# A change to a kernel

A Trainium2 kernel in raw Bass. Each change is traced through the code before it is run; then its result is given, and at the end why.

## The kernel

This version passes the check below. Parts that the changes do not touch are left out, as marked.

~~~python
from contextlib import ExitStack
import concourse.bass as bass
from concourse import mybir
F32 = mybir.dt.float32
BF16 = mybir.dt.bfloat16
I32 = mybir.dt.int32
ALU = mybir.AluOpType
ACT = mybir.ActivationFunctionType
AX = mybir.AxisListType
P = 128
T = 8192
NT = T // P
NB = 32
E = 8
C = 128
HID = 512
SL = 256
NX0 = 2 * T // SL + E - 1
NX1 = 2 * T // SL
CAP = 2048
# ... lines 21 to 33 stand in the diff
    v = ap.unsqueeze(axis)
    shape = list(v.shape)
    shape[axis] = n
    return v.to_broadcast(shape)
def route_step(u):
# ... lines 39 to 42 left out
    return {10: 1, 11: 1, 16: 1, 22: 1, 28: 1}.get(u, 1 if 29 <= u < 60 else 0)
def scatter_steps():
    steps, n = {}, 0
    for u in range(35, NU):
        for _ in range((1, 1, 2, 1, 0, 0)[u % 6]):
            if n < 2 * NT:
                steps.setdefault(u, []).append((n // 2, n % 2))
                n += 1
    while n < 2 * NT:
        steps.setdefault(NU, []).append((n // 2, n % 2))
# ... lines 53 to 56 left out
def pair_of(u):
    if u >= 3 and (u - 3) % 2 == 0 and (u - 3) // 2 < 3 * NB:
        q = (u - 3) // 2
        return q, (0, 1) if q % 3 == 1 else (0, 1, 2, 3)
    if u >= 4 and (u - 4) % 2 == 0 and ((u - 4) // 2) % 3 == 1 and (u - 4) // 2 < 3 * NB:
        return (u - 4) // 2, (2, 3)
# ... lines 63 to 76 stand in the diff
class Order:
    def __init__(self, engine, sem):
        self.engine, self.sem, self.n = engine, sem, 0
    def mark(self, instruction):
        instruction.then_inc(self.sem, 1)
        self.n += 1
        return self.n
    def wait(self, n=None):
        self.engine.wait_ge(self.sem, self.n if n is None else n)
class Sems:
    pass
class Mem:
    pass
def memory(nc, ctx, a, out):
    m = Mem()
    def sbx(stack, name, shape, dt=F32):
        return stack.enter_context(nc.sbuf_tensor("s_" + name, shape, dt))
# ... lines 94 to 97 left out
    m.PS = [ps[:, 512 * k:512 * k + 512] for k in range(8)]
# ... lines 99 to 102 left out
    m.xd1 = nc.dram_tensor("xd1", (NX1 * SL + 2 * T, C), F32, kind="Internal").ap()
    m.yd1 = nc.dram_tensor("yd1", (NX1 * SL, C), F32, kind="Internal").ap()
    m.x1d = nc.dram_tensor("x1d", (T, C), F32, kind="Internal").ap().rearrange("(i p) c -> p i c", p=P)
# ... lines 106 to 108 left out
    m.XTp = sb("XT", [P, T + 16])
    m.XT = m.XTp[:, 8:8 + T]
# ... lines 111 to 114 left out
    m.slots = sb("slots", [P, 2, NT], I32)
    m.gslot = sb("gslot", [P, 2, NT], I32)
    m.wgt = sb("wgt", [P, 2, NT])
    m.LG = sb("LG", [P, NT, E])
    m.mv = sb("mv", [P, NT, 2])
    m.rstd = sb("rstd", [P, NT])
    m.pw = sb("pw", [P, 2])
    m.scl = sb("scl", [P, 2])
    m.wgA = sb("wgA", [P, 2, E])
    m.bias8 = sb("bias8", [P, E])
# ... lines 125 to 128 left out
    m.tix = small[:, 72:144]
    m.pcol = small[:, 144:145]
    m.eoff = small[:, 146:154]
    m.mk = [small[:, 154 + j:155 + j] for j in range(4)]
# ... lines 133 to 145 stand in the diff
        r.base = sbx(stack, nm + "base", [P, 4, E])
        r.cnt = sbx(stack, nm + "cnt", [P, E])
        return r
    at = ExitStack()
    m.SC = sbx(at, "SC", [P, NT, E])
    m.upb = sbx(at, "upb", [P, E, 4])
    m.big = sbx(at, "big", [P, E, 72])
    m.r0 = routing(at, "r0")
    m.r0.sc = m.SC
    m.zero = sbx(at, "zero", [P, 2048])
    m.cs = sbx(at, "cs", [P, 512])
    m.W0 = sbx(at, "W0", [P, 9, P])
    m.RT = [sbx(at, f"RT{k}", [P, 512]) for k in range(2)]
    m.RQ = [sbx(at, f"RQ{k}", [P, 256]) for k in range(2)]
    m.KK = [sbx(at, f"KK{k}", [P, 2, 256]) for k in range(2)]
# ... lines 161 to 168 left out
    x.n, x.base, x.NWB, x.NXB = NX0, 0, 5, 6
# ... lines 170 to 198 left out
    m.W1 = from_rs([3, P])
# ... lines 200 to 206 left out
    m.MR = from_rs([2, 16])
    m.MS = [from_rs([2, P], BF16) for k in range(2)]
    m.SS = from_rs([2 * KEPT, C])
# ... lines 210 to 228 stand in the diff
    x.X = [sbx(bt, f"X1_{k}", [P, 2, C]) for k in range(4)]
    m.b1s, m.b2s = sbx(bt, "b1s", [P, E, 4]), sbx(bt, "b2s", [P, E, C])
    bt.close()
# ... lines 232 to 253 left out
    m.ZX = [carve([4, C]) for k in range(NF)]
    return m
def semaphores(nc, ctx):
    s = Sems()
    def sem(name):
        return ctx.enter_context(nc.semaphore(name))
    s.bar = sem("barrier")
    s.v_seq = sem("v_seq")
    s.const, s.upb, s.sw, s.zero, s.w0, s.c1, s.bb = (sem("l_" + n) for n in ("const", "upb", "sw", "zero", "w0", "c1", "bb"))
    s.x = [sem(f"l_x{k}") for k in range(8)]
    s.scat0, s.scat1 = sem("l_scat0"), sem("l_scat1")
    s.zero_ready, s.var, s.rstd, s.norm, s.xpose, s.xt, s.logits = (sem(n) for n in (
        "zero_ready", "var", "rstd", "norm", "xpose", "xt", "logits"))
    s.gate, s.gate_exp, s.onehot, s.cnt, s.cnt_sb, s.rank, s.total, s.total_sb, s.low, s.low_used, s.slots, s.idx, s.ub = (
        sem(n) for n in ("gate", "gate_exp", "onehot", "cnt", "cnt_sb", "rank", "total", "total_sb", "low", "low_used",
# ... lines 269 to 272 left out
    s.W = [[sem(f"l_W{n}_{k}") for k in range((5, 2)[n])] for n in range(2)]
    s.X = [[sem(f"l_X{n}_{k}") for k in range((6, 4)[n])] for n in range(2)]
    s.Y = [[sem(f"l_Y{n}_{k}") for k in range(2)] for n in range(2)]
    s.sup, s.hact, s.sdown = (sem(n) for n in ("sup", "hact", "sdown"))
    s.xb = [sem(f"l_xb{k}") for k in range(5)]
    s.yg = [sem(f"l_yg{k}") for k in range(3)]
    s.x1d = [sem(f"l_x1d{k}") for k in range(5)]
    s.comb, s.u, s.tanh, s.oproj, s.p6, s.x1, s.lg1, s.lg_sb = (sem(n) for n in (
        "comb", "u", "tanh", "oproj", "p6", "x1", "lg1", "lg_sb"))
    s.zw, s.zv, s.xw, s.qp, s.kp, s.vp, s.qs, s.ks, s.vn, s.q4, s.k4 = (sem(n) for n in (
        "zw", "zv", "xw", "qp", "kp", "vp", "qs", "ks", "vn", "q4", "k4"))
    s.scl_a, s.scl, s.max, s.maxv, s.neg, s.mturn, s.mvt = (sem(n) for n in (
        "scl_a", "scl", "max", "maxv", "neg", "mturn", "mvt"))
    s.sc, s.ex, s.wv, s.rec, s.yn, s.o1, s.given = (sem(n) for n in ("sc", "ex", "wv", "rec", "yn", "o1", "given"))
    s.zg = [sem(f"l_zg{k}") for k in range(NF)]
    s.zx = [sem(f"l_zx{k}") for k in range(NF)]
    s.out = [sem(f"l_out{k}") for k in range(NF)]
# ... lines 290 to 305 left out
def expert_rows(e, m, s, x, n):
    X, Y = s.X[n], s.Y[n]
    def load(i):
        if i >= x.NXB:
            e.wait_ge(s.turn, x.base + i - x.NXB + 1)
        e.dma_start(x.X[i % x.NXB][:], x.xr[i]).then_inc(X[i % x.NXB], 16)
    def store(i):
        e.wait_ge(s.y, x.base + i + 1)
        e.dma_start(x.yr[i], x.Y[i % 2][:]).then_inc(Y[i % 2], 16)
    for i in range(4):
        load(i)
    if n == 0:
        first_stage_loads(e, m, s)
    for i in range(x.n):
        if i >= 1:
            store(i - 1)
        if n == 0 and 1 <= i < x.n - 4:
            expert_weights(e, m, s, i + 4)
        if i + 4 < x.n:
            load(i + 4)
    store(x.n - 1)
    e.wait_ge(Y[0], 16 * ((x.n + 1) // 2))
    e.wait_ge(Y[1], 16 * (x.n // 2))
def second_weights(e, m, s, w):
    x = m.x1
    if w >= 2:
        e.wait_ge(s.edown, x.base + 8 * (w - 1))
    e.dma_start(x.W[w % 2][:, 0, :], m.a["w1"][w]).then_inc(s.W[1][w % 2], 16)
    e.dma_start(x.W[w % 2][:, 1, :], m.a["w2"][w].rearrange("(p j) n -> p (j n)", j=4)).then_inc(s.W[1][w % 2], 16)
def load_rows(e, m, s, g):
    if g >= 5:
        e.wait_ge(s.norm, 8 + g - 4)
        e.wait_ge(s.x1d[g % 5], 16 * (g // 5))
    e.dma_start(m.XB[g % 5][:], m.xv[:, 4 * g:4 * g + 4, :]).then_inc(s.xb[g % 5], 16)
def second_constants(e, m, s):
    a = m.a
    e.wait_ge(s.oproj, -(-m.rs_constants // 512))
    for d, src in ((m.W1, a["w1a"].rearrange("c (m n) -> c m n", m=3)), (m.OW, a["o_w"]),
# ... lines 344 to 347 left out
        e.dma_start(d, src).then_inc(s.c1, 16)
# ... lines 349 to 358 left out
def sync_program(e, m, s):
# ... lines 360 to 367 left out
    for d, rows in ((m.xd0, NX0 * SL), (m.xd1[0:NX1 * SL, :], NX1 * SL)):
        v = d.rearrange("(p t) c -> p (t c)", p=P)
        w = rows * C // P
        for o in range(0, w, 2048):
            n = min(2048, w - o)
            e.dma_start(v[:, o:o + n], m.zero[:, 0:n]).then_inc(s.zero, 16)
    e.wait_ge(s.zero, 272)
    for i in range(m.x0.NWB):
# ... lines 376 to 381 stand in the diff
        if g >= 2 and g + 3 < NG:
            load_rows(e, m, s, g + 3)
        if g == 5:
# ... lines 385 to 408 stand in the diff
    e.indirect_dma_start(out=xd, out_offset=bass.IndirectOffsetOnAxis(ap=m.slots[:, k, i:i + 1], axis=0),
                         in_=m.XN[:, i, :], in_offset=None).then_inc(sem, 16)
def query_sum(e, m, s, b, x):
# ... lines 412 to 415 left out
    e.tensor_tensor(m.RQ[q % 2][:], rt[:, 0:256], rt[:, 256:512], ALU.add).then_inc(s.rq, 1)
def causal(e, m, s, u):
    sel = m.S1[u % 3][:].rearrange("p (b q) -> p b q", q=P)
    e.wait_ge(s.ev1, u + 1)
    e.affine_select(out=sel, in_=sel, pattern=[[0, 8], [1, P]], compare_op=ALU.is_ge, fill=0.0, base=0,
                    channel_multiplier=-1).then_inc(s.mask, 1)
def windows(e, m, s, b):
    src, dst = m.XTp[:], m.XW[b % 3][:].rearrange("p q n -> p (q n)")
    e.wait_ge(s.zw, 3)
    if b >= 3:
        e.wait_ge(s.kp, b - 2)
        e.wait_ge(s.vp, b - 2)
    e.tensor_copy(view(dst, 0, [[128, 4], [1, 64]]), view(src, b * 256 + 8, [[0, 4], [4, 64]]))
    e.tensor_copy(view(dst, 64, [[128, 4], [3, 20], [1, 3]]), view(src, b * 256 + 1, [[64, 4], [4, 20], [1, 3]])
                  ).then_inc(s.xw, 1)
def slot_moment(e, s, t, n):
    if n == 0 and t >= 1:
        e.wait_ge(s.wv, 2 * t)
    elif n in (1, 2, 5, 6):
        e.wait_ge(s.sc, 4 * t + {1: 1, 2: 2, 5: 3, 6: 4}[n])
    elif n == 3:
        e.wait_ge(s.kp, min(t + 3, NB))
# ... lines 438 to 441 left out
    elif n == 8:
        e.wait_ge(s.qp, min(t + 4, NB))
def gpsimd_program(e, m, s):
# ... lines 445 to 458 left out
    scatters = scatter_steps()
    for u in range(-1, NU):
# ... lines 461 to 467 left out
        for i, k in scatters.get(u, []):
            e.wait_ge(s.slots, 1)
# ... lines 470 to 475 left out
    for g in range(NG + 3):
        if g < NG:
            if g >= 3:
                e.wait_ge(s.comb, g - 2)
            for c in range(4):
                for k in range(2):
# ... lines 482 to 486 left out
                    if g >= 2 and n == 5:
                        e.wait_ge(s.sdown, g - 1)
# ... lines 489 to 493 left out
                                         in_offset=bass.IndirectOffsetOnAxis(ap=m.gslot[:, k, 4 * g + c:4 * g + c + 1], axis=0)
                                         ).then_inc(s.yg[g % 3], 16)
        if g >= 3:
# ... lines 497 to 525 stand in the diff
                                     in_offset=bass.IndirectOffsetOnAxis(ap=m.gslot[:, r, 4 * p + c:4 * p + c + 1], axis=0)
                                     ).then_inc(s.zg[p % NF], 16)
def route_consts(e, m, s, r):
    e.dma_start(r.low[:], m.a["c_low"]).then_inc(s.const, 16)
    e.dma_start(r.ones[:], m.a["c_ones"]).then_inc(s.const, 16)
def query_masks(e, m, s, b, kind, js):
# ... lines 532 to 535 left out
    for j in js:
        i = e.mul(m.QM[b % 2][:, kind, j, :], m.RQ[q % 2][:], m.mk[j])
        if j == 3:
            i.then_inc(s.qm, 1)
def value_copy(e, m, s, b):
    dst = view(m.VM[b % 2][:], 0, [[128, 8], [40, 4], [1, 8]])
    src = m.PS[7][:, 0:256].rearrange("p (g h d) -> p g h d", g=8, h=4)
# ... lines 543 to 546 left out
    e.copy(dst, src).then_inc(s.vm, 1)
def first_scores_copy(e, m, s, u):
    e.wait_ge(s.sc1, u + 1)
    if u >= 3:
        e.wait_ge(s.prod, u - 2)
# ... lines 552 to 567 stand in the diff
    e.wait_ge(s.kp, b + 1)
# ... lines 569 to 575 stand in the diff
        e.wait_ge(s.max, 4 * (b - 1))
    for j in range(4):
        i = e.mul(m.K4[b % 2][:, j, :, :], m.KS[b % 3][:], m.mk[j])
# ... lines 579 to 587 stand in the diff
def maximum_copy(e, m, s, b):
    e.wait_ge(s.mturn, b + 1)
    e.wait_ge(s.qp, min(b + 3, NB))
    if b >= 2:
        e.wait_ge(s.sc, 4 * (b - 1))
    e.copy(m.MVt[b % 2][64:128, :], m.PS[7][64:128, 256:384].bitcast(BF16)).then_inc(s.mvt, 1)
def exponents(e, m, s, b, hp):
    n = 2 * b + hp
    for half in range(2):
        e.wait_ge(s.sc, 2 * n + half + 1)
        if b >= 1 and half == 0:
            e.wait_ge(s.wv, n - 1)
        e.activation(m.PX[hp][:, 2 * half:2 * half + 2, :].rearrange("p r n -> p (r n)"),
                     m.ps[:, (2 + 2 * half) * 512:(4 + 2 * half) * 512], ACT.Exp, scale=m.scl[:, 0:1]).then_inc(s.ex, 1)
def expert_act(e, m, s, x, n, func, bias):
# ... lines 603 to 606 left out
    for i in range(x.n):
        for j in range(4):
            e.wait_ge(s.eup, 4 * (x.base + i) + j + 1)
            if x.base + i >= 2:
                e.wait_ge(s.edown, x.base + i - 1)
# ... lines 612 to 614 left out
def shared_act(e, m, s, g):
    if g >= 2:
        e.wait_ge(s.sdown, g - 1)
    for j in range(4):
        e.wait_ge(s.sup, 4 * g + j + 1)
        e.activation(m.H[g % 2][:, j, :], m.PS[(4 * g + j) % 3], ACT.Gelu, bias=m.sbu[:, j:j + 1]).then_inc(s.hact, 1)
def end_act(e, m, s, g, k):
    if k == 0:
        e.wait_ge(s.u, g + 1)
        if g >= 2:
            e.wait_ge(s.p6, g - 1)
        for c in range(4):
            i = e.activation(m.EX[g % 2][:, c, :], m.U[g % 2][:, c, :], ACT.Tanh, scale=m.am[g % 2][:, 4 + c:5 + c])
        i.then_inc(s.tanh, 1)
    if k == 1:
        e.wait_ge(s.xpose, 17 + g)
        e.copy(m.XT[:, g * 512:g * 512 + 512], m.PS[7][:]).then_inc(s.xt, 1)
    if k == 2:
        e.wait_ge(s.lg1, g + 1)
        e.copy(m.LG[:, 4 * g:4 * g + 4, :].rearrange("p c n -> p (c n)"), m.PS[7][:, 0:4 * E]).then_inc(s.lg_sb, 1)
def scalar_program(e, m, s):
    a = m.a
    for dst, src in ((m.ident[:], a["c_ident"]), (m.small[:], a["c_small"]), (m.wgA[:, 0, :], a["g0"]),
                     (m.wgA[:, 1, :], a["g1"]), (m.bias8[:], a["bias"].partition_broadcast(P)),
                     (m.scl[:], a["us"].partition_broadcast(P))):
        e.dma_start(dst, src).then_inc(s.const, 16)
    e.wait_ge(s.const, 96)
# ... lines 642 to 644 left out
    for g in range(16):
        e.wait_ge(s.xpose, g + 1)
        e.copy(m.XT[:, g * 512:g * 512 + 512], m.PS[g % 2][:]).then_inc(s.xt, 1)
# ... lines 648 to 651 left out
    e.wait_ge(s.gate, 1)
    e.activation(m.SC[:], m.SC[:], ACT.Exp, scale=-1.0).then_inc(s.gate_exp, 1)
    for u in range(-1, NU + 4):
# ... lines 655 to 667 left out
        if v == 2 and b >= 1:
            e.wait_ge(s.pv, 3 * b)
            e.copy(m.RS[:, (b - 1) * 256:b * 256], m.PS[6][:, 0:256]).then_inc(s.yt, 1)
    expert_act(e, m, s, m.x0, 0, ACT.Gelu, lambda i, j: m.UB[:, i, j:j + 1])
    e.wait_ge(s.sw, 80)
    shared_act(e, m, s, 0)
# ... lines 674 to 712 stand in the diff
            e.activation(m.ZE[p % NF], m.ZU[p % NF], ACT.Tanh, scale=0.5).then_inc(s.ftanh, 1)
        if t + 1 < NB:
            queries_apart(e, m, s, t + 1, (0, 1))
        if t < NB:
            exponents(e, m, s, t, 1)
        if t + 1 < NB:
            queries_apart(e, m, s, t + 1, (2, 3))
            maximum_copy(e, m, s, t + 1)
        if t + 3 < NB:
            queries_copy(e, m, s, t + 3)
        if t == MOE_AFTER:
            expert_act(e, m, s, m.x1, 1, ACT.Relu, lambda i, j: m.b1s[:, i // 8, j:j + 1])
def route_dve(e, m, s, o, r, layer):
    O, O2, SA, TS, pos, sf, base = r.O, r.O2, r.SA, r.TS, r.pos, r.sf, r.base
# ... lines 727 to 732 left out
    for k in range(2):
# ... lines 734 to 752 left out
        else:
            e.tensor_tensor(O[:, 1, :, :], bcast(rr, 2, E), k3, ALU.is_equal).then_inc(s.onehot, 1)
# ... lines 755 to 766 left out
    e.wait_ge(s.cnt, layer + 1)
    e.tensor_copy(r.cnt[:], bank[:, 0:E]).then_inc(s.cnt_sb, 1)
    yield
    e.wait_ge(s.cnt_sb, layer + 1)
    e.wait_ge(s.const, (128, 176)[layer])
    e.tensor_tensor(SA, bcast(r.low[:], 2, E), bcast(r.cnt[:], 1, 2 * NT), ALU.mult).then_inc(s.rank, 1)
    yield
    ex, inc, cnt = TS, SA, base[:, 3, :]
# ... lines 775 to 780 left out
    for k in range(2):
        half = ex[:, k * NT:(k + 1) * NT, :]
        e.wait_ge(s.low, 2 * layer + k + 1)
        e.tensor_tensor(half, r.O[:, k, :, :], bank[:].rearrange("p (i e) -> p i e", e=E), ALU.mult).then_inc(s.low_used, 1)
        yield
    e.wait_ge(s.low_used, 2 * layer + 2)
# ... lines 787 to 815 left out
    if layer == 0:
        o.mark(e.tensor_tensor(sf[:], sf[:], pos[:], ALU.add))
        o.wait()
        e.tensor_copy(fl, sf[:]).then_inc(s.slots, 1)
# ... lines 820 to 833 left out
    e.wait_ge(s.const, 176)
# ... lines 835 to 844 left out
    e.tensor_copy(fl, h).then_inc(s.slots, 1)
    yield
def gate_first(e, m, s, o):
    sc, base = m.SC, m.r0.base
    e.wait_ge(s.logits, 1)
    e.wait_ge(s.const, 96)
    e.tensor_tensor(sc[:], m.PS[6][:].rearrange("p (i e) -> p i e", e=E), bcast(m.bias8[:], 1, NT), ALU.add).then_inc(s.gate, 1)
    e.wait_ge(s.gate_exp, 1)
# ... lines 853 to 874 left out
    for q in range(E):
        o.mark(e.tensor_scalar(oh, eid, float(q), None, ALU.is_equal))
        o.wait()
        o.mark(e.tensor_tensor(ub2, bcast(oh, 2, 4), bcast(m.upb[:, q, :], 1, 72), ALU.mult))
        o.wait()
        if q < E - 1:
            o.mark(e.tensor_tensor(UB, UB, ub2, ALU.add))
        else:
            e.tensor_tensor(UB, UB, ub2, ALU.add).then_inc(s.ub, 1)
# ... lines 884 to 889 stand in the diff
    yield
    yield
    e.wait_ge(s.gate_exp, 2)
    o.mark(e.tensor_reduce(mx[:], sc[:], AX.X, ALU.add))
    o.wait()
    o.mark(e.reciprocal(mx[:], mx[:]))
    o.wait()
    o.mark(e.tensor_tensor(sc[:], sc[:], bcast(mx[:], 2, E), ALU.mult))
    yield
    yield from route_dve(e, m, s, o, m.r1, 1)
def statistics(e, m, s, o, i0, n, src, w6, tmp):
    done = [o.mark(e.bn_stats(w6[:, k, :], src[:, k, :])) for k in range(n)]
# ... lines 902 to 906 left out
    e.tensor_scalar(tmp[:, 0:n], m.mv[:, i0:i0 + n, 1], 1e-5, None, ALU.add).then_inc(s.var, 1)
def normalise(e, m, s, i0, n, src):
# ... lines 909 to 911 left out
    i.then_inc(s.norm, 1)
def rotate(e, m, s, b, x):
# ... lines 914 to 918 left out
    e.tensor_tensor(rt[:], m.PS[7], m.cs[:], ALU.mult).then_inc(s.rt, 1)
    if x % 2 == 1:
# ... lines 921 to 923 left out
        e.tensor_tensor(m.KK[b % 2][:, x // 2, :], rt[:, 0:256], rt[:, 256:512], ALU.add).then_inc(s.ka, 1)
def end_dve(e, m, s, o, g, k):
    U, YG, X, am = m.U[g % 2], m.YG[g % 3], m.XB[g % 5], m.am[g % 2]
    if k == 0:
        shared = m.PS[4 + g % 2]
        e.wait_ge(s.sdown, g + 1)
# ... lines 930 to 947 left out
        e.tensor_scalar(am[:, 4:8], am[:, 0:4], 0.05, None, ALU.mult).then_inc(s.u, 1)
    if k == 1:
# ... lines 950 to 956 left out
        i.then_inc(s.p6, 1)
        e.wait_ge(s.p6, g + 1)
        e.wait_ge(s.xb[g % 5], 16 * (g // 5 + 1))
        e.tensor_tensor(X[:], U[:], X[:], ALU.add).then_inc(s.x1, 1)
        e.wait_ge(s.x1, g + 1)
# ... lines 962 to 967 left out
def maxima_dve(e, m, s, b, hf):
    n = 2 * b + hf
    for rp in (1, 0):
        e.wait_ge(s.max, 2 * n + 2 - rp)
        if b >= 2 and hf == 0 and rp == 1:
            e.wait_ge(s.neg, b - 1)
        e.tensor_reduce(m.MM[b % 2][:, hf, 8 * rp:8 * rp + 8],
                        m.ps[:, 1024 * rp:1024 * rp + 1024].rearrange("p (x n) -> p x n", x=8), AX.X, ALU.max).then_inc(s.maxv, 1)
def split_max(e, m, s, o, b):
    MM, MR, MS = m.MM[b % 2], m.MR, m.MS[b % 2]
    high, middle, low = (MS[:, :, 64 + 16 * p:80 + 16 * p] for p in range(3))
    e.wait_ge(s.maxv, 4 * b + 4)
    if b >= 2:
        e.wait_ge(s.mturn, b - 1)
    o.mark(e.tensor_copy(high, MM))
    o.wait()
    o.mark(e.tensor_tensor(MR, MM, high, ALU.subtract))
    o.wait()
    o.mark(e.tensor_copy(middle, MR))
    o.wait()
    e.tensor_tensor(low, MR, middle, ALU.subtract).then_inc(s.neg, 1)
def divide_second(e, m, s, b):
    e.wait_ge(s.wv, 2 * b + 2)
    e.reciprocal(m.RC[:], m.PS[6][:, 256:512]).then_inc(s.rec, 1)
# ... lines 992 to 994 left out
    e.tensor_tensor(m.YC[:], m.PS[6][:, 0:256], m.RC[:], ALU.mult).then_inc(s.yn, 1)
def keep_second(e, m, s, b):
    at = 2 * (b % KEPT)
    e.wait_ge(s.o1, b + 1)
    if b >= KEPT:
        e.wait_ge(s.taken, (b - KEPT) // 2 + 1)
    e.tensor_tensor(m.SS[:, at:at + 2, :], m.PS[6][:, 0:256].rearrange("p (c n) -> p c n", c=2), bcast(m.OB, 1, 2),
                    ALU.add).then_inc(s.given, 1)
def combine_last(e, m, s, o, p):
    z = p % NF
    U, ZG = m.ZU[z], m.ZG[z]
    e.wait_ge(s.zg[z], 128 * (p // NF + 1))
    if p >= NF:
        e.wait_ge(s.fx, p - NF + 1)
# ... lines 1009 to 1015 left out
def gate_last(e, m, s, p):
    z, at = p % NF, 4 * (p % (KEPT // 2))
# ... lines 1018 to 1021 left out
    e.tensor_tensor(U, U, m.SS[:, at:at + 4, :], ALU.mult).then_inc(s.taken, 1)
    e.wait_ge(s.taken, p + 1)
    e.scalar_tensor_tensor(U, m.ZE[z], 1.0, U, ALU.add, ALU.mult).then_inc(s.fex, 1)
    e.wait_ge(s.fex, p + 1)
    e.wait_ge(s.zx[z], 16 * (p // NF + 1))
    e.scalar_tensor_tensor(m.ZX[z], U, 0.5, m.ZX[z], ALU.mult, ALU.add).then_inc(s.fx, 1)
def expert_dve(e, m, s, x, n, bias):
    if n == 1:
        e.wait_ge(s.bb, 32)
    def turned(i):
        e.wait_ge(s.turn, x.base + i + 1)
        if x.base + i >= 2:
            e.wait_ge(s.eup, 4 * (x.base + i - 1))
        e.tensor_copy(x.XG[i % 2][:], m.PS[6 + i % 2][:, 0:SL]).then_inc(s.xg, 1)
    def result(i):
        e.wait_ge(s.edown, x.base + i + 1)
# ... lines 1038 to 1041 left out
        e.tensor_tensor(x.Y[i % 2][:], m.PS[4 + i % 2][:, 0:SL].rearrange("p (t c) -> p t c", t=2),
                        bcast(bias(i), 1, 2), ALU.add).then_inc(s.y, 1)
# ... lines 1044 to 1050 left out
def vector_program(e, m, s):
# ... lines 1052 to 1069 left out
    gate = gate_first(e, m, s, o)
    for u in range(-1, NU + 4):
        v, b = u % 6, u // 6
        if 0 <= u < NU:
# ... lines 1074 to 1080 left out
            e.tensor_tensor(m.PP[u % 4][:], m.PB[u % 2], m.S1[u % 3][:], ALU.mult).then_inc(s.prod, 1)
        for _ in range(route_step(u)):
            next(gate, None)
# ... lines 1084 to 1090 left out
    for g in range(NG + 3):
        if 0 <= g - 3 < NG:
            end_dve(e, m, s, o, g - 3, 2)
        if g < NG:
# ... lines 1095 to 1137 stand in the diff
            keep_second(e, m, s, t)
            expert_dve(e, m, s, m.x1, 1, lambda i: m.b2s[:, i // 8, :])
def route_counts(e, m, s, r, layer):
    bank = m.PS[7]
    e.wait_ge(s.onehot, layer + 1)
    e.wait_ge(s.const, (128, 176)[layer])
    for x in range(E):
        i = e.matmul(bank[:, x:x + 1], r.O2[:, :, x], r.ones[:, 0:1], start=(x == 0), stop=(x == E - 1), skip_group_check=True)
    i.then_inc(s.cnt, 1)
def route_total(e, m, s, r):
    e.wait_ge(s.cnt_sb, 1)
    e.matmul(m.PS[7][:, 0:E], r.ones[:], r.cnt[:], start=True, stop=True).then_inc(s.total, 1)
def route_ranks(e, m, s, r, layer, k):
    bank = m.PS[7]
    e.wait_ge(s.rank, layer + 1)
    e.matmul(bank, r.low[:], r.O[:, k, :, :].rearrange("p i e -> p (i e)"), start=True, stop=False)
    e.matmul(bank, r.ones[:], r.SA[:, k * NT:(k + 1) * NT, :].rearrange("p i e -> p (i e)"), start=False,
             stop=True).then_inc(s.low, 1)
def projection(e, m, s, b, x):
# ... lines 1157 to 1165 left out
    if x == 0 and b in ROUTED_BY[2:]:
        e.wait_ge(s.low_used, ROUTED_BY.index(b) - 1)
    xt = m.XT[:, b * 256:b * 256 + 256]
    e.matmul(m.PS[7][:, 0:256], m.W0[:, 2 * x, :], xt, start=True, stop=True)
    e.matmul(m.PS[7][:, 256:512], m.W0[:, 2 * x + 1, :], xt, start=True, stop=True).then_inc(s.proj, 1)
# ... lines 1171 to 1205 left out
def weigh_first(e, m, s, q, heads):
# ... lines 1207 to 1212 left out
    if q == 0:
        e.wait_ge(s.gate, 1)
# ... lines 1215 to 1217 left out
                         m.PP[(2 * q + c // 2) % 4][:, (c % 2) * 512 + h * P:(c % 2) * 512 + (h + 1) * P],
                         start=(pair == 0 and h == 0), stop=(h == 3 and pair != 1), skip_group_check=True)
    if heads[-1] == 3:
        i.then_inc(s.pv, 1)
# ... lines 1222 to 1255 stand in the diff
        e.wait_ge(s.ex, 4 * (b - 1) + 1)
    if 2 * b + hf >= 1:
        e.wait_ge(s.maxv, 2 * (2 * b + hf))
# ... lines 1259 to 1265 stand in the diff
        i = e.matmul(near, m.identb[:], bcast(m.MQ[:, hf, 64:128], 1, 4), start=False, stop=True, skip_group_check=True)
        if r % 2 == 1:
            i.then_inc(s.max, 1)
def turn_max(e, m, s, b):
    e.wait_ge(s.neg, b + 1)
# ... lines 1271 to 1277 stand in the diff
def second_scores(e, m, s, b, hp):
    k = b % 2
    e.wait_ge(s.q4, b + 1)
    e.wait_ge(s.ks, b + 1)
# ... lines 1282 to 1284 left out
    for qb in range(4):
        for r in range(4):
            out = m.PS[2 + r].rearrange("p (x q n) -> p x q n", x=2, q=4)[:, :, qb, :]
            e.matmul(out, m.KS[b % 3][32 * r:32 * r + 32, qb, :], m.Q4[k][32 * r:32 * r + 32, 2 * hp:2 * hp + 2, qb * 64:qb * 64 + 64],
                     start=(qb == 0), stop=False, skip_group_check=True)
def less_maximum(e, m, s, b, hp):
    k = b % 2
    e.wait_ge(s.mvt, b + 1)
    for r in range(4):
# ... lines 1294 to 1296 left out
        if r % 2 == 1:
            i.then_inc(s.sc, 1)
def weigh(e, m, s, b, hp):
    P4, PX = m.PS[6], m.PX[hp]
    e.wait_ge(s.ex, 4 * b + 2 * hp + 2)
    e.wait_ge(s.vn, b + 1)
    e.wait_ge(s.zv, 4)
# ... lines 1304 to 1307 left out
        for qb in range(4):
# ... lines 1309 to 1321 left out
def expert_pe(e, m, s, x, n):
    PS = m.PS
# ... lines 1324 to 1330 left out
    def turn(i):
        e.wait_ge(s.X[n][i % x.NXB], 16 * (i // x.NXB + 1))
        if x.base + i >= 2:
            e.wait_ge(s.xg, x.base + i - 1)
# ... lines 1335 to 1337 left out
    def up(i):
        W = weights(i)
        e.wait_ge(s.xg, x.base + i + 1)
        for j in range(4):
            if x.base + i >= 1:
                e.wait_ge(s.eact, 4 * (x.base + i - 1) + j + 1)
            e.matmul(PS[j][:, 0:SL], W[:, 0, j * P:(j + 1) * P], x.XG[i % 2][:], start=True, stop=True).then_inc(s.eup, 1)
    def down(i):
        W = weights(i)
        e.wait_ge(s.eact, 4 * (x.base + i) + 4)
        if x.base + i >= 2:
            e.wait_ge(s.y, x.base + i - 1)
# ... lines 1350 to 1362 left out
def shared_up(e, m, s, g):
    for j in range(4):
        n = 4 * g + j
        if n >= 3:
            e.wait_ge(s.hact, n - 2)
        e.matmul(m.PS[n % 3], m.swu[:, j * P:(j + 1) * P], m.XT[:, g * 512:(g + 1) * 512], start=True, stop=True).then_inc(s.sup, 1)
def shared_down(e, m, s, g):
    pb = m.PS[4 + g % 2]
    e.wait_ge(s.hact, 4 * g + 4)
# ... lines 1372 to 1379 left out
    i.then_inc(s.sdown, 1)
def end_pe(e, m, s, g, k):
    if k == 0:
        if g >= 2:
            e.wait_ge(s.p6, g - 1)
        for c in range(4):
            i = e.matmul(m.PS[(6, 3)[g % 2]][:, c * P:(c + 1) * P], m.RS[:, (4 * g + c) * P:(4 * g + c + 1) * P], m.WO[:],
                         start=True, stop=True)
        i.then_inc(s.oproj, 1)
    if k == 1:
        e.wait_ge(s.norm, 9 + g)
        if g >= 1:
            e.wait_ge(s.lg_sb, g)
        for c in range(4):
            i = e.transpose(m.PS[7][:, c * P:(c + 1) * P], m.XN[:, 4 * g + c, :], m.ident[:])
        i.then_inc(s.xpose, 1)
    if k == 2:
        e.wait_ge(s.xt, 17 + g)
        for c in range(4):
            x = 4 * g + c
            i = e.matmul(m.PS[7][:, c * E:(c + 1) * E], m.XT[:, x * P:(x + 1) * P], m.wgA[:, 1, :], start=True, stop=True)
        i.then_inc(s.lg1, 1)
def tensor_program(e, m, s):
    PS = m.PS
    e.wait_ge(s.const, 96)
    for k in range(8):
        e.wait_ge(s.norm, k + 1)
        for q in range(2):
            g = 2 * k + q
            if g >= 2:
                e.wait_ge(s.xt, g - 1)
# ... lines 1411 to 1413 left out
        e.wait_ge(s.xt, 2 * k + 2)
# ... lines 1415 to 1426 left out
    for u in range(-1, NU + 4):
# ... lines 1428 to 1443 left out
        if v == 3 and b + 2 in ROUTED_BY:
            e.wait_ge(s.rt, 4 * (b + 1) + 4)
            stage = ROUTED_BY.index(b + 2)
            if stage == 0:
                route_counts(e, m, s, m.r0, 0)
            elif stage == 1:
                route_total(e, m, s, m.r0)
            else:
                route_ranks(e, m, s, m.r0, 0, stage - 2)
        if v == 4 and b + 2 < NB:
            projection(e, m, s, b + 2, 0)
    e.wait_ge(s.yt, NB)
# ... lines 1456 to 1462 stand in the diff
            end_pe(e, m, s, g - 5, 2)
        if g < NG:
            shared_down(e, m, s, g)
        if 0 <= g - 1 < NG:
# ... lines 1467 to 1499 stand in the diff
            second_scores(e, m, s, t, 1)
            less_maximum(e, m, s, t, 1)
        if t + 1 < NB:
# ... lines 1503 to 1512 stand in the diff
            e.wait_ge(s.maxv, 4 * t + 8)
            e.wait_ge(s.ex, 4 * t + 4)
            e.wait_ge(s.given, t + 1)
            e.wait_ge(s.mvt, t + 2)
            e.wait_ge(s.qs, t + 4)
            expert_pe(e, m, s, m.x1, 1)
# ... lines 1519 to 1535 left out
def _constants():
# ... lines 1537 to 1548 left out
    c["c_tok"] = np.tile(NX1 * SL + np.arange(2 * NT, dtype=f) * P, (P, 1)).astype(f)
# ... lines 1550 to 1565 left out
    mk = np.zeros((64, 4, 64), f)
    for q in range(4):
        qs = 64 * q + np.arange(64)
# ... lines 1569 to 1614 left out
~~~

## The check

Each version is built for the chip and then run in the instruction-level simulator with its race detector on. The run must end, and the outputs must be finite and agree with the reference within bounds. A version can fail by a data race, a semaphore race, a deadlock, NaN or inf, wrong values, a read of memory that it has not written, or a refusal by the build. The simulator fills memory that was never written with NaN and refuses most reads of bytes that still belong to an earlier tile.

## Change 1, to the kernel above

~~~diff
--- before.py
+++ after.py
@@ -21,13 +21,12 @@
 NEG = -1.0e30
 NU = NB * 6
 NG = NT // 4
-KEPT = 18
+KEPT = 20
 NF = 3
-MOE_AFTER = 15
+MOE_AFTER = 16
 ROUTED_BY = [3, 4, 5, 6]
 NP = NB // 2
-SCATTER_AT = [9, 8, 7, 5, 6, 3, 2, 4, 1, 0]
-GATHER_AT = [0, 1, 2, 3, 4, 5, 6, 7]
+MOMENTS = [9, 8, 7, 5, 6, 3, 2, 4, 1, 0]
 def view(ap, off, dims):
     return bass.AP(tensor=ap.tensor, offset=ap.offset + off, ap=[list(ap.ap[0])] + [list(d) for d in dims])
 def bcast(ap, axis, n):
@@ -63,14 +62,19 @@
     return None, ()
 def scatter_slots():
     slots, n = {}, 0
-    for t in range(2, MOE_AFTER + 1):
-        upto = min(10 * (t - 2) + 6, 2 * NT)
+    for t in range(4, MOE_AFTER + 1):
+        upto = min(10 * (t - 3), 2 * NT)
         slots[t] = [(k // 2, k % 2) for k in range(n, upto)]
         n = upto
     return slots
-def final_pair(t, step):
-    p = t - step - MOE_AFTER - 1
-    return p if 0 <= p < NP else None
+def gather_slots():
+    first = MOE_AFTER + 1
+    slots = {t: [] for t in range(first, NB)}
+    for n in range(8 * NP):
+        slots[first + n * (NB - first) // (8 * NP)].append((n // 8, n % 8 // 2, n % 2))
+    return slots
+def pairs_combined(t):
+    return [p for p, c, r in gather_slots().get(t - 1, []) if c == 3 and r == 1]
 def barrier(e, s, upto):
     e.drain().then_inc(s.bar, 1)
     e.wait_ge(s.bar, upto)
@@ -133,13 +137,13 @@
     lg_words = m.LG[:].rearrange("p i e -> p (i e)")
     m.idxw, m.idxb = (lg_words[:, 72 * k:72 * k + 72].bitcast(I32) for k in range(2))
     m.UB = lg_words[:, 144:432].rearrange("p (i j) -> p i j", j=4)
-    def routing(stack, nm, mem=None):
+    def routing(stack, nm):
         r = Mem()
         r.O = sbx(stack, nm + "O", [P, 2, NT, E])
         r.O2 = r.O[:].rearrange("p k i e -> p (k i) e")
         r.low = sbx(stack, nm + "low", [P, P])
         r.ones = sbx(stack, nm + "ones", [P, P])
-        SA, TS = mem if mem else (sbx(stack, nm + x, [P, 2 * NT, E]) for x in ("SA", "TS"))
+        SA, TS = (sbx(stack, nm + x, [P, 2 * NT, E]) for x in ("SA", "TS"))
         r.SA, r.TS = SA[:, :, :], TS[:, :, :]
         r.pos = sbx(stack, nm + "pos", [P, 2 * NT])
         r.sf = sbx(stack, nm + "sf", [P, 2 * NT])
@@ -210,19 +214,25 @@
     assert taken[0] <= NT * C
     bt = ExitStack()
     m.XW = [sbx(bt, f"XW{k}", [P, 4, P]) for k in range(3)]
-    m.QS = [sbx(bt, f"QS{k}", [P, 256]) for k in range(2)]
+    m.QS = [sbx(bt, f"QS{k}", [P, 256]) for k in range(3)]
     m.KS = [sbx(bt, f"KS{k}", [P, 4, P]) for k in range(3)]
+    m.K4 = [sbx(bt, f"K4{k}", [P, 4, 4, P]) for k in range(2)]
     m.Q4 = [sbx(bt, f"Q4{k}", [P, 4, 256]) for k in range(2)]
-    m.K4 = [sbx(bt, f"K4{k}", [P, 4, 4, P]) for k in range(2)]
+    m.ON = sbx(bt, "ON", [P, 4, 32])
+    r = m.r1 = Mem()
+    r.low, r.ones = sbx(bt, "r1low", [P, P]), sbx(bt, "r1ones", [P, P])
     m.VN = [sbx(bt, f"VN{k}", [P, 4, 16, 32]) for k in range(2)]
-    m.ON = sbx(bt, "ON", [P, 4, 32])
     m.PX = [sbx(bt, f"PX{k}", [P, 4, 512]) for k in range(2)]
     m.RC = sbx(bt, "RC", [P, 256])
     m.YC = sbx(bt, "YC", [P, 256])
+    r.O = sbx(bt, "r1O", [P, 2, NT, E])
+    r.O2 = r.O[:].rearrange("p k i e -> p (k i) e")
+    r.pos, r.sf = sbx(bt, "r1pos", [P, 2 * NT]), sbx(bt, "r1sf", [P, 2 * NT])
+    r.base, r.cnt = sbx(bt, "r1base", [P, 4, E]), sbx(bt, "r1cnt", [P, E])
     m.small1 = sbx(bt, "small1", [P, 2 * NT])
     m.mx = sbx(bt, "mx", [P, NT])
-    m.r1 = routing(bt, "r1", [m.SS[:, 20 + 8 * k:28 + 8 * k, :].rearrange("p a (i e) -> p (a i) e", e=E) for k in range(2)])
-    m.r1.sc = m.LG
+    r.SA, r.TS = (m.SS[:, 20 + 8 * k:28 + 8 * k, :].rearrange("p a (i e) -> p (a i) e", e=E) for k in range(2))
+    r.sc = m.LG
     x = m.x1 = Mem()
     x.n, x.base, x.NWB, x.NXB = NX1, NX0, 2, 4
     x.W = [sbx(bt, f"W1_{k}", [P, 2, 512]) for k in range(2)]
@@ -376,6 +386,8 @@
         expert_weights(e, m, s, i)
     e.wait_ge(s.scat0, 16 * 2 * NT)
     expert_rows(e, m, s, m.x0, 0)
+    e.dma_start(m.r1.low[:], a["c_low"]).then_inc(s.const, 16)
+    e.dma_start(m.r1.ones[:], a["c_ones"]).then_inc(s.const, 16)
     for g in range(NG):
         e.wait_ge(s.x1, g + 1)
         e.dma_start(m.x1d[:, 4 * g:4 * g + 4, :], m.XB[g % 5][:]).then_inc(s.x1d[g % 5], 16)
@@ -385,24 +397,23 @@
             second_constants(e, m, s)
     for k in range(5):
         e.wait_ge(s.x1d[k], 16 * len(range(k, NG, 5)))
-    barrier(e, s, 5)
+    e.wait_ge(s.norm, 8 + NG)
+    e.dma_start(m.small1[:], a["c_tok"]).then_inc(s.const, 16)
     e.dma_start(m.b1s[:], a["b1"].rearrange("e (p j) -> p e j", j=4)).then_inc(s.bb, 16)
     e.dma_start(m.b2s[:], a["b2"].partition_broadcast(P)).then_inc(s.bb, 16)
     for w in range(2):
         second_weights(e, m, s, w)
-    for t in range(NB + 2):
-        p = final_pair(t, 0)
-        if p is not None:
-            if p >= NF:
-                e.wait_ge(s.out[p % NF], 16 * (p // NF))
-            e.dma_start(m.ZX[p % NF], m.x1d[:, 4 * p:4 * p + 4, :]).then_inc(s.zx[p % NF], 16)
-        p = final_pair(t, 2)
-        if p is not None:
+    e.wait_ge(s.scat1, 16 * 2 * NT)
+    expert_rows(e, m, s, m.x1, 1)
+    for t in range(MOE_AFTER + 1, NB + 3):
+        for p in pairs_combined(t - 1):
             e.wait_ge(s.fx, p + 1)
             e.dma_start(m.ov[:, 4 * p:4 * p + 4, :], m.ZX[p % NF]).then_inc(s.out[p % NF], 16)
-        if t == MOE_AFTER:
-            e.wait_ge(s.scat1, 16 * 2 * NT)
-            expert_rows(e, m, s, m.x1, 1)
+        for p, c, r in gather_slots().get(t, []):
+            if c + r == 0:
+                if p >= NF:
+                    e.wait_ge(s.out[p % NF], 16 * (p // NF))
+                e.dma_start(m.ZX[p % NF], m.x1d[:, 4 * p:4 * p + 4, :]).then_inc(s.zx[p % NF], 16)
     for k in range(NF):
         e.wait_ge(s.out[k], 16 * len(range(k, NP, NF)))
 def scatter_rows(e, m, xd, sem, i, k):
@@ -497,29 +508,36 @@
             r = g - 3
             e.wait_ge(s.var, 9 + r)
             e.tensor_tensor(m.rstd[:, 4 * r:4 * r + 4], m.tmp[r % 4][:, 0:4], half.to_broadcast([P, 4]), ALU.pow).then_inc(s.rstd, 1)
-    barrier(e, s, 5)
-    for x in (m.XW[0][:], m.XW[1][:], m.XW[2][:], m.MS[0], m.MS[1]):
-        e.memset(x, 0.0).then_inc(s.zw, 1)
-    for b in range(3):
-        windows(e, m, s, b)
+        if g == NG - 3:
+            for x in (m.XW[0][:], m.XW[1][:], m.XW[2][:], m.MS[0], m.MS[1]):
+                e.memset(x, 0.0).then_inc(s.zw, 1)
+            windows(e, m, s, 0)
+        if g == NG - 1:
+            windows(e, m, s, 1)
+            e.wait_ge(s.sdown, NG)
+            for x in (m.VN[0], m.VN[1], m.ON):
+                e.memset(x[:], 0.0).then_inc(s.zv, 1)
+            e.wait_ge(s.zv, 3)
+            e.memset(view(m.ON[:], 0, [[40, 4], [1, 8]]), 1.0).then_inc(s.zv, 1)
+    windows(e, m, s, 2)
+    gathers = gather_slots()
     scatters = scatter_slots()
     for t in range(NB):
-        p = final_pair(t, 0)
-        rows = scatters.get(t, [])
-        if p == 0:
+        rows, back = scatters.get(t, []), gathers.get(t, [])
+        if t == MOE_AFTER + 1:
             e.wait_ge(s.edown, NX0 + NX1)
             for k in range(2):
                 e.wait_ge(s.Y[1][k], 16 * len(range(k, NX1, 2)))
-        at = SCATTER_AT[10 - len(rows):]
+        at, gat = sorted(MOMENTS[10 - len(rows):]), sorted(MOMENTS[10 - len(back):])
         for n in range(10):
             if n == 4 and t + 3 < NB:
                 windows(e, m, s, t + 3)
             slot_moment(e, s, t, n)
             if n in at:
                 e.wait_ge(s.slots, 2)
-                scatter_rows(e, m, m.xd1, s.scat1, *rows[sorted(at).index(n)])
-            if p is not None and n in GATHER_AT:
-                c, r = divmod(GATHER_AT.index(n), 2)
+                scatter_rows(e, m, m.xd1, s.scat1, *rows[at.index(n)])
+            if n in gat:
+                p, c, r = back[gat.index(n)]
                 if p >= NF and c + r == 0:
                     e.wait_ge(s.fcomb, p - NF + 1)
                 e.indirect_dma_start(out=m.ZG[p % NF][:, c, r, :], out_offset=None, in_=m.yd1,
@@ -552,16 +570,16 @@
     e.mul(m.S1[u % 3][:], m.PA, 1.0 / 64.0).then_inc(s.ev1, 1)
 def queries_copy(e, m, s, b):
     e.wait_ge(s.qp, b + 1)
-    if b >= 2:
-        e.wait_ge(s.max, 4 * (b - 1))
-        e.wait_ge(s.q4, b - 1)
-    e.copy(m.QS[b % 2][:], m.PS[7][:, 0:256]).then_inc(s.qs, 1)
+    if b >= 3:
+        e.wait_ge(s.max, 4 * (b - 2))
+        e.wait_ge(s.q4, b - 2)
+    e.copy(m.QS[b % 3][:], m.PS[7 if b >= 3 else 0][:, 0:256]).then_inc(s.qs, 1)
 def queries_apart(e, m, s, b, js):
     e.wait_ge(s.qs, b + 1)
     if b >= 2:
         e.wait_ge(s.sc, 4 * (b - 1))
     for j in js:
-        i = e.mul(m.Q4[b % 2][:, j, :], m.QS[b % 2][:], m.mk[j])
+        i = e.mul(m.Q4[b % 2][:, j, :], m.QS[b % 3][:], m.mk[j])
         if j == 3:
             i.then_inc(s.q4, 1)
 def keys_copy(e, m, s, b):
@@ -569,7 +587,7 @@
     if b >= 3:
         e.wait_ge(s.sc, 4 * (b - 2))
         e.wait_ge(s.k4, b - 2)
-    e.copy(m.KS[b % 3][:].rearrange("p q n -> p (q n)"), m.PS[7]).then_inc(s.ks, 1)
+    e.copy(m.KS[b % 3][:].rearrange("p q n -> p (q n)"), m.PS[7 if b >= 2 else 1]).then_inc(s.ks, 1)
 def keys_apart(e, m, s, b):
     e.wait_ge(s.ks, b + 1)
     if b >= 2:
@@ -579,9 +597,9 @@
     i.then_inc(s.k4, 1)
 def value_pad(e, m, s, b):
     dst = view(m.VN[b % 2][:], 0, [[128, 16], [40, 4], [1, 8]])
-    src = m.PS[7].rearrange("p (g h d) -> p g h d", g=16, h=4)
+    src = m.PS[7 if b else 2].rearrange("p (g h d) -> p g h d", g=16, h=4)
     e.wait_ge(s.vp, b + 1)
-    e.wait_ge(s.zv, 2)
+    e.wait_ge(s.zv, 4)
     if b >= 2:
         e.wait_ge(s.wv, 2 * (b - 1))
     e.copy(dst, src).then_inc(s.vn, 1)
@@ -674,39 +692,43 @@
     for g in range(NG + 5):
         if 0 <= g - 5 < NG:
             end_act(e, m, s, g - 5, 1)
+        if g in (NG + 1, NG + 2):
+            queries_copy(e, m, s, g - NG)
         if g + 1 < NG:
             shared_act(e, m, s, g + 1)
-        if 0 <= g - 5 < NG:
+        if g == NG + 3:
+            queries_apart(e, m, s, 0, range(4))
+            maximum_copy(e, m, s, 0)
+        if 0 <= g - 5 < NG - 1:
             end_act(e, m, s, g - 5, 2)
         if 0 <= g - 1 < NG:
             end_act(e, m, s, g - 1, 0)
-    barrier(e, s, 5)
-    e.activation(m.scl[:, 1:2], m.scl[:, 0:1], ACT.Exp, scale=-1.0).then_inc(s.scl_a, 1)
-    e.dma_start(m.small1[:], m.a["c_tok"]).then_inc(s.const, 16)
-    route_consts(e, m, s, m.r1)
-    queries_copy(e, m, s, 0)
-    e.wait_ge(s.gate, 2)
-    e.activation(m.LG[:], m.LG[:], ACT.Exp).then_inc(s.gate_exp, 1)
-    keys_copy(e, m, s, 0)
-    keys_apart(e, m, s, 0)
-    value_pad(e, m, s, 0)
-    queries_copy(e, m, s, 1)
-    keys_copy(e, m, s, 1)
-    queries_apart(e, m, s, 0, range(4))
-    keys_apart(e, m, s, 1)
-    queries_copy(e, m, s, 2)
-    maximum_copy(e, m, s, 0)
+        if g == NG - 1:
+            queries_copy(e, m, s, 0)
+            keys_copy(e, m, s, 0)
+        if g == NG:
+            e.activation(m.scl[:, 1:2], m.scl[:, 0:1], ACT.Exp, scale=-1.0).then_inc(s.scl_a, 1)
+            keys_apart(e, m, s, 0)
+            value_pad(e, m, s, 0)
+        if g == NG + 1:
+            keys_copy(e, m, s, 1)
+        if g == NG + 2:
+            keys_apart(e, m, s, 1)
     e.wait_ge(s.scl, 1)
     for t in range(NB + 1):
+        if t == 1:
+            e.wait_ge(s.gate, 2)
+            e.activation(m.LG[:], m.LG[:], ACT.Exp).then_inc(s.gate_exp, 1)
         if t < NB:
             exponents(e, m, s, t, 0)
+        if t == 0:
+            end_act(e, m, s, NG - 1, 2)
         if t + 2 < NB:
             keys_copy(e, m, s, t + 2)
             keys_apart(e, m, s, t + 2)
         if t + 1 < NB:
             value_pad(e, m, s, t + 1)
-        p = final_pair(t, 1)
-        if p is not None:
+        for p in pairs_combined(t):
             e.wait_ge(s.fcomb, p + 1)
             if p >= NF:
                 e.wait_ge(s.fex, p - NF + 1)
@@ -884,6 +906,7 @@
         yield
 def gate_second(e, m, s, o):
     mx, sc = m.mx, m.LG
+    e.wait_ge(s.lg_sb, NG)
     o.mark(e.tensor_reduce(mx[:], sc[:], AX.X, ALU.max))
     o.wait()
     e.tensor_tensor(sc[:], sc[:], bcast(mx[:], 2, E), ALU.subtract).then_inc(s.gate, 1)
@@ -1095,43 +1118,44 @@
             end_dve(e, m, s, o, g, 0)
         if 0 <= g - 1 < NG:
             end_dve(e, m, s, o, g - 1, 1)
-    barrier(e, s, 5)
+        if g == NG + 1:
+            e.wait_ge(s.scl_a, 1)
+            o.mark(e.tensor_scalar(m.scl[:, 1:2], m.scl[:, 1:2], 1.0, None, ALU.add))
+            o.wait()
+            o.mark(e.reciprocal(m.scl[:, 1:2], m.scl[:, 1:2]))
+            o.wait()
+            e.tensor_scalar(m.scl[:, 0:1], m.scl[:, 1:2], 8.0 ** -0.5, None, ALU.mult).then_inc(s.scl, 1)
+            maxima_dve(e, m, s, 0, 0)
+        if g == NG + 2:
+            maxima_dve(e, m, s, 0, 1)
+            split_max(e, m, s, o, 0)
     gate = gate_second(e, m, s, o)
-    next(gate)
-    for x in (m.VN[0], m.VN[1], m.ON):
-        e.memset(x[:], 0.0).then_inc(s.zv, 1)
-    e.wait_ge(s.zv, 3)
-    e.memset(view(m.ON[:], 0, [[40, 4], [1, 8]]), 1.0).then_inc(s.zv, 1)
-    e.wait_ge(s.scl_a, 1)
-    o.mark(e.tensor_scalar(m.scl[:, 1:2], m.scl[:, 1:2], 1.0, None, ALU.add))
-    o.wait()
-    o.mark(e.reciprocal(m.scl[:, 1:2], m.scl[:, 1:2]))
-    o.wait()
-    e.tensor_scalar(m.scl[:, 0:1], m.scl[:, 1:2], 8.0 ** -0.5, None, ALU.mult).then_inc(s.scl, 1)
-    for hf in range(2):
-        maxima_dve(e, m, s, 0, hf)
-    split_max(e, m, s, o, 0)
-    for _ in range(14):
-        next(gate)
     for t in range(NB + 1):
-        for _ in range((2, 1, 1)[t] if t < 3 else 0):
-            next(gate)
         if t + 1 < NB:
             maxima_dve(e, m, s, t + 1, 0)
+        if t in (2, 3):
+            next(gate)
         if t >= 1 and t - 1 != MOE_AFTER:
             divide_second(e, m, s, t - 1)
-        p = final_pair(t, 1)
-        if p is not None:
+        if t == 2:
+            next(gate)
+            next(gate)
+        for p in pairs_combined(t):
             combine_last(e, m, s, o, p)
         if t >= 1 and t - 1 != MOE_AFTER:
             keep_second(e, m, s, t - 1)
         if t + 1 < NB:
             maxima_dve(e, m, s, t + 1, 1)
+        if t == 3:
+            next(gate)
+        if t + 1 < NB:
             split_max(e, m, s, o, t + 1)
-        if t == 2:
+        for _ in range({0: 1, 1: 13}.get(t, 0)):
+            next(gate)
+        if t == 3:
             for _ in gate:
                 pass
-        if p is not None:
+        for p in pairs_combined(t):
             gate_last(e, m, s, p)
         if t == MOE_AFTER:
             divide_second(e, m, s, t)
@@ -1222,34 +1246,49 @@
 def queries_second(e, m, s, b):
     if b == 0:
         e.wait_ge(s.c1, 112)
-    elif b == 2:
-        e.wait_ge(s.ks, 2)
+        e.wait_ge(s.hact, 4 * NG)
+    elif b < 3:
+        e.wait_ge(s.qs, b)
     else:
-        e.wait_ge(s.vn, max(b - 1, 1))
-    e.matmul(m.PS[7][:, 0:256], m.W1[:, 0, :], m.XT[:, b * 256:b * 256 + 256], start=True, stop=True).then_inc(s.qp, 1)
+        e.wait_ge(s.vn, b - 1)
+    e.matmul(m.PS[7 if b >= 3 else 0][:, 0:256], m.W1[:, 0, :], m.XT[:, b * 256:b * 256 + 256], start=True,
+             stop=True).then_inc(s.qp, 1)
 def keys_second(e, m, s, b):
     e.wait_ge(s.xw, b + 1)
     e.wait_ge(s.qs, b + 1)
-    if b >= 2:
+    if b == 1:
+        e.wait_ge(s.ks, 1)
+    if b == 2:
+        e.wait_ge(s.lg_sb, NG)
+    if b >= 3:
         e.wait_ge(s.mvt, b - 1)
-    if b == 2:
+    if b == 4:
         e.wait_ge(s.cnt_sb, 2)
-    if b in (3, 4):
-        e.wait_ge(s.low_used, b)
-    e.matmul(m.PS[7], m.W1[:, 1, :], m.XW[b % 3][:].rearrange("p q n -> p (q n)"), start=True, stop=True).then_inc(s.kp, 1)
+    if b == 5:
+        e.wait_ge(s.low_used, 3)
+    e.matmul(m.PS[7 if b >= 2 else 1], m.W1[:, 1, :], m.XW[b % 3][:].rearrange("p q n -> p (q n)"), start=True,
+             stop=True).then_inc(s.kp, 1)
 def values_second(e, m, s, b):
     e.wait_ge(s.xw, b + 1)
-    e.wait_ge(s.ks, min(b + 2, NB) if b else 1)
+    if b:
+        e.wait_ge(s.ks, min(b + 2, NB))
+    if b == 4:
+        e.wait_ge(s.low_used, 4)
     if b == NB - 1:
         e.wait_ge(s.mvt, NB - 1)
     for q in range(4):
-        i = e.matmul(m.PS[7][:, q * P:(q + 1) * P], m.XW[b % 3][:, q, :], m.W1[:, 2, :], start=True, stop=True)
+        i = e.matmul(m.PS[7 if b else 2][:, q * P:(q + 1) * P], m.XW[b % 3][:, q, :], m.W1[:, 2, :], start=True, stop=True)
     i.then_inc(s.vp, 1)
 def maxima_pe(e, m, s, b, hf):
     x2 = b % 2
     if hf == 0:
         e.wait_ge(s.qs, b + 1)
         e.wait_ge(s.k4, b + 1)
+        if b == 0:
+            e.wait_ge(s.qs, 3)
+            e.wait_ge(s.ks, 2)
+            e.wait_ge(s.vn, 1)
+            e.wait_ge(s.p6, NG)
         if b >= 2:
             e.wait_ge(s.ex, 4 * (b - 2) + 3)
     elif b >= 1:
@@ -1259,7 +1298,7 @@
     for q2 in range(2):
         for r in range(4):
             qb = 2 * hf + q2
-            e.matmul(m.PS[r][64 * q2:64 * q2 + 64, :], m.QS[x2][32 * r:32 * r + 32, qb * 64:qb * 64 + 64],
+            e.matmul(m.PS[r][64 * q2:64 * q2 + 64, :], m.QS[b % 3][32 * r:32 * r + 32, qb * 64:qb * 64 + 64],
                      m.K4[x2][32 * r:32 * r + 32, :, qb, :], start=True, stop=False, skip_group_check=True)
     for r in (2, 3, 0, 1):
         near = m.PS[r].rearrange("p (h n) -> p h n", h=4)[:, :, 64:128]
@@ -1271,7 +1310,7 @@
     if b >= 1:
         e.wait_ge(s.vn, b + 1)
     else:
-        e.wait_ge(s.qs, 3)
+        e.wait_ge(s.xt, 16 + NG - 1)
     for hf in range(2):
         i = e.transpose(m.PS[7][:, 256 + hf * 64:256 + hf * 64 + 64].bitcast(BF16), m.MS[b % 2][:, hf, :], m.identb[:])
     i.then_inc(s.mturn, 1)
@@ -1456,7 +1495,7 @@
     expert_pe(e, m, s, m.x0, 0)
     e.wait_ge(s.sw, 80)
     shared_up(e, m, s, 0)
-    for g in range(NG + 5):
+    for g in range(NG + 3):
         if g + 1 < NG:
             shared_up(e, m, s, g + 1)
         if 0 <= g - 5 < NG:
@@ -1467,33 +1506,51 @@
             end_pe(e, m, s, g - 1, 0)
         if 0 <= g - 4 < NG:
             end_pe(e, m, s, g - 4, 1)
-    barrier(e, s, 5)
-    for b in range(2):
-        queries_second(e, m, s, b)
-        keys_second(e, m, s, b)
-        if b == 0:
+        if g == NG - 1:
+            queries_second(e, m, s, 0)
+            keys_second(e, m, s, 0)
             values_second(e, m, s, 0)
-    queries_second(e, m, s, 2)
-    for hf in range(2):
-        maxima_pe(e, m, s, 0, hf)
-    turn_max(e, m, s, 0)
-    e.wait_ge(s.qs, 3)
-    e.wait_ge(s.mvt, 1)
-    route_counts(e, m, s, m.r1, 1)
+        if g in (NG, NG + 1):
+            queries_second(e, m, s, g - NG + 1)
+        if g == NG:
+            keys_second(e, m, s, 1)
+        if g == NG + 1:
+            maxima_pe(e, m, s, 0, 0)
+        if g == NG + 2:
+            maxima_pe(e, m, s, 0, 1)
     for t in range(NB + 1):
+        if t == 0:
+            turn_max(e, m, s, 0)
         if t + 1 < NB:
             maxima_pe(e, m, s, t + 1, 0)
         if t >= 1 and t - 1 != MOE_AFTER:
             weigh(e, m, s, t - 1, 1)
+        if t == 0:
+            e.wait_ge(s.mvt, 1)
+            end_pe(e, m, s, NG - 2, 2)
+            end_pe(e, m, s, NG - 1, 1)
+        if t in (2, 3):
+            e.wait_ge(s.mvt, t + 1)
+            e.wait_ge(s.qs, t + 3)
+        if t == 2:
+            route_counts(e, m, s, m.r1, 1)
+        if t == 3:
+            route_ranks(e, m, s, m.r1, 1, 0)
         if t < NB:
             second_scores(e, m, s, t, 0)
             less_maximum(e, m, s, t, 0)
+        if t == 0:
+            end_pe(e, m, s, NG - 1, 2)
         if t + 2 < NB:
             keys_second(e, m, s, t + 2)
         if t >= 1 and t - 1 != MOE_AFTER:
             output_second(e, m, s, t - 1)
         if t + 1 < NB:
             maxima_pe(e, m, s, t + 1, 1)
+        if t == 3:
+            e.wait_ge(s.ks, 6)
+            route_ranks(e, m, s, m.r1, 1, 1)
+        if t + 1 < NB:
             values_second(e, m, s, t + 1)
         if t < NB:
             weigh(e, m, s, t, 0)
@@ -1503,10 +1560,6 @@
             turn_max(e, m, s, t + 1)
         if t + 3 < NB:
             queries_second(e, m, s, t + 3)
-        if t < 2:
-            e.wait_ge(s.qs, t + 4)
-            e.wait_ge(s.mvt, t + 2)
-            route_ranks(e, m, s, m.r1, 1, t)
         if t == MOE_AFTER:
             weigh(e, m, s, t, 1)
             output_second(e, m, s, t)
~~~

### Trace

1. Hunks in diff order.
   - Constants: KEPT 20, MOE_AFTER 16, `MOMENTS`. New `scatter_slots`, `gather_slots` and `pairs_combined`.
   - Memory: a third QS; K4, ON, r1low and r1ones move earlier; r1's tiles are spelled out.
   - Sync: r1 constants after the first `expert_rows`, `small1` after norm 24, the barrier gone, the final loop rewritten.
   - GpSimd: memsets and windows 0 and 1 inside the g loop, ZG timing changed, VN/ON memsets taken from the vector engine.
   - Scalar: three QS; Q, K, V evacuated from PS0, PS1, PS2 for early b; prologue spread over g=15..19.
   - Vector: scl and b=0 maxima at g=17 and 18; gate steps moved to t=0..3.
   - PE: prologue inside the g loop; last `end_pe` calls in t=0; routing at t=2 and 3.

2. Removed barrier and XT. `windows` waits only zw (and kp, vp for b>=3). Could `windows(0)` at GpSimd g=13 read unwritten XT? That iteration first waits var 9+10=19, which needs vector group 10. Its `end_dve(10,0)` waits sdown 11. Before `shared_down(10)`, PE runs `end_pe(5,2)`, which waits xt 22, so XT block 5 is written. Window 0 reads columns -7 to 244 only. Windows 1 and 2 need block 1 at most. Window 3 follows the slot-3 wait kp 3, and `keys_second(2)` waits lg_sb 16. All closed.

3. Early banks. `queries_second(0)` waits hact 64, so shared Gelu reads of PS0..2 are over. Q1 waits qs 1, K1 waits ks 1 and qs 2, Q2 waits qs 2. `maxima_pe(0,0)` overwrites PS0..3 after qs 3, ks 2, vn 1 and p6 16; p6 16 also covers the odd-group output projection in PS3. No unordered bank access appears.

4. Deadlock across PE and scalar at g=16..20. PE g=16 stops in K1 on qs 2. Scalar g=16 needs xpose 28 (PE g=15), lg1 12 (PE g=16, earlier), u 16 and zv 4; zv needs sdown 16 only. Scalar g=17 needs xpose 29, issued at PE g=16 before Q1, then copies Q1. PE g=17 waits qs 3; scalar g=18 supplies it after xpose 30, issued earlier at PE g=17. Scalar's lg1 14 wait comes after that copy, while PE's `end_pe(13,2)` comes after `maxima_pe(0,0)`. No cycle.

5. Tail of the second router. PE t=0: `turn_max(0)` waits neg 1 and xt 31. Scalar g=19 gives xt 31, then copies the maximum (mvt 1), then waits lg1 15. PE runs `maxima_pe(1,0)` needing maxv 4 (vector g=17, 18), waits mvt 1, then gives lg1 15 and, after lg_sb 15, xpose 32. Scalar g=20 gives xt 32. Scalar t=0 takes `exponents(0,0)` before lg1 16, and PE issues scores before that matmul. The order agrees. PS7 is written after mvt 1, lg_sb 15 and xt 32 in turn.

6. Gate generator. The old count was 1+14, then 2, 1, 1; the new is 1, 13, then 1+2 at t=2, then 1+1 at t=3, and the drain. The nineteenth call is the same. `gate_second` waits lg_sb 16 at vector t=0, which scalar t=0 gives; scalar waits gate 2 only at t=1. PE `route_counts` at t=2 waits mvt 3 and qs 5, both from t=1. `keys_second(4)` waits cnt_sb 2. At t=3 `route_ranks(0)` follows mvt 4 and qs 6, `keys_second(5)` waits low_used 3, rank 1 follows ks 6, and `values_second(4)` waits low_used 4. PS7 is always drained first. Some yields of `route_dve` are left out, so the call on which cnt falls is unseen.

7. Constants semaphore. 96 + 32 give 128; low, ones and small1 give 176. Can the sync increments meet layer 0's wait of 128? They follow scat0, which follows slots, which follow that wait. The total 176 means all have landed, as the Trainium skill's DMA page requires of a full count.

8. Scatters: t=4..16 at 10 each give 130, capped at 128. Slots reach 2 at vector t=3. Gathers: 128 over 15 steps, at most 9 per step against 10 moments. Pair 0 is combined at t=18, pair 12 at 30, pairs 13 and 14 both at 31, pair 15 at 32.

9. Can ZX loads deadlock? Pair 3 loads at t=19, and the store of pair 0 is issued first at t=19. Pair 15 loads at 31 and pair 12 stores at 31, before it in the body. ZG for p=15 at t=31 waits fcomb 13, given at vector t=30. Store of pair 15 falls at t=33, inside the range to 34.

10. SS with KEPT 20: `gate_last` uses rows 4*(p%10) and `keep_second` 2*(b%20); both cover 40 rows. Router rows 20..35 are b=10..17, after the route ends at t=3. For b=20, taken 1 is met at t=21, with three pairs already taken. Pair 14 at t=31 needs b=29, kept by t=30. Pair 15 at t=32 needs b=31, kept earlier in that step. The RS assert depends on left-out sizes.

11. QS with three buffers: copy b overwrites b-3 after max 4*(b-2) and q4 b-2, so every reader has ended. VN is padded after zv 4. scl: the scalar Exp precedes scl_a, and scalar waits scl 1 before exponents.

12. Overlaid bytes. QS, KS, K4, XW and r1low are now written while the combine phase runs. MS lies in RS beyond the constants; at g=13 the var wait already proves eleven oproj groups read. VN waits sdown 16, and small1, b1s, W1 and X1 wait norm 24 plus the x1d counts. The tiles under the early ones are in left-out lines, so their addresses cannot be settled. The reordered allocation fits these waits, and no printed line contradicts it.

13. The forecast is a pass. The riskiest new access is `windows(0)` without a barrier, closed by `e.wait_ge(s.var, 9 + r)` through sdown to `e.wait_ge(s.xt, 17 + g)`. The residue is a race on an overlaid tile whose address is unseen.

Verdict before the run: it passes the check (chance of passing: 73 in 100).

### Result

The version passed the check.

## Why change 1 passed

A near version deadlocked:

~~~text
DeadlockException: Deadlock detected!
simulate(): machine quiescent with 6 timeline(s) still parked — deadlock:
  Core 0: SP waits for an instruction of its own.
  Core 0: SP is stuck at I-2278 (DMACopy, kernel.py:413): l_out0 (Sem236) is 0 and must be >= 16. SP I-2280 (DMACopy, kernel.py:416) would add 16, but comes 1 instruction after this wait, on the same engine; 5 more instructions would add to it.
  Core 0: PL is stuck at I-14355 (RegisterMove, just before kernel.py:543): sc (Sem223) is 88 and must be >= 89. PE I-27694 (Matmult, kernel.py:1334) would add 1, but comes 20 instructions after I-27673, where PE is stuck; 39 more instructions would add to it.
[cut]
~~~

From that version to this one:

~~~diff
--- before.py
+++ after.py
@@ -407,4 +407,7 @@
     expert_rows(e, m, s, m.x1, 1)
     for t in range(MOE_AFTER + 1, NB + 3):
+        for p in pairs_combined(t - 1):
+            e.wait_ge(s.fx, p + 1)
+            e.dma_start(m.ov[:, 4 * p:4 * p + 4, :], m.ZX[p % NF]).then_inc(s.out[p % NF], 16)
         for p, c, r in gather_slots().get(t, []):
             if c + r == 0:
@@ -412,7 +415,4 @@
                     e.wait_ge(s.out[p % NF], 16 * (p // NF))
                 e.dma_start(m.ZX[p % NF], m.x1d[:, 4 * p:4 * p + 4, :]).then_inc(s.zx[p % NF], 16)
-        for p in pairs_combined(t - 1):
-            e.wait_ge(s.fx, p + 1)
-            e.dma_start(m.ov[:, 4 * p:4 * p + 4, :], m.ZX[p % NF]).then_inc(s.out[p % NF], 16)
     for k in range(NF):
         e.wait_ge(s.out[k], 16 * len(range(k, NP, NF)))
~~~

The narrowest place is the new output loop on the sync engine. `if p >= NF:` makes the ZX load of pair p wait until the store of pair p-3 has raised `s.out[p % NF]`.

The load falls at step 17 + 120p//128. The store falls two steps after the last gather of pair p-3, at 19 + (120p-255)//128. For p = 3 to 15 these are the same step: 19 for pair 3, 31 for pair 15. Only the order inside the loop body decides. The `for p in pairs_combined(t - 1)` store loop stands first, so on the engine's in-order stream the increment is issued before the wait. That store needs `s.fx` of pair p-3, whose own load was issued earlier.

The near version has the two blocks swapped. Its message shows exactly this: SP stuck with l_out0 at 0, needing 16, and I-2280, on the same engine just after the wait, would add 16. The GpSimd stall on `sc` likely follows: without pair 3's ZX, `gate_last` waits on `s.zx[z]` and holds up Vector, then PE.

The deciding rule is from code and message: an engine cannot pass a wait that only its own later instruction meets.

On a chip. No chip run of this version is shown, and a pass in the simulator leaves that open.

The trace in hindsight. The forecast was right. Step 9 decided it: the store of pair 0 precedes the load of pair 3 at t=19, and likewise pairs 12 and 15 at t=31.

Step 2, "Window 0 reads columns -7 to 244 only": the second copy ends at 1+192+76+2 = 271, less 8, column 263. This is still inside block 0.

Step 4, "zv needs sdown 16 only": GpSimd reaches those memsets at g=15 after also waiting comb 13, var 21 and zw 3. None of these closes a cycle.

Step 12 rested on left-out layout lines, and step 6 on unseen yields. The pass settles both doubts for the simulator. Step 13 ranked `windows(0)` riskiest, though the near run failed in step 9's loop.

To carry over. When a loop on one engine both stores a ring buffer and reloads it behind the store's semaphore, compute the steps of the store and of the reload; where they coincide, check that the store stands first in the body.
